# A change to a kernel

A Trainium2 kernel in raw Bass. Each change is traced through the code before it is run; then its result is given, and at the end why.

## The inputs

The reference program's inputs, by name, type and shape:

~~~text
x: float32 [32, 64, 128]
ctx_1024: float32 [32, 1601, 128]
L0_xattn_qkv_w: float32 [384, 128]
L0_xattn_qkv_b: float32 [384]
L0_xattn_sa_out_w: float32 [128, 128]
L0_xattn_sa_out_b: float32 [128]
L0_xattn_in_proj_w: float32 [384, 128]
L0_xattn_in_proj_b: float32 [384]
L0_xattn_mha_out_w: float32 [128, 128]
L0_xattn_mha_out_b: float32 [128]
L0_xattn_lin1_w: float32 [512, 128]
L0_xattn_lin1_b: float32 [512]
L0_xattn_lin2_w: float32 [128, 512]
L0_xattn_lin2_b: float32 [128]
L0_xattn_ln1_g: float32 [128]
L0_xattn_ln1_b: float32 [128]
L0_xattn_ln2_g: float32 [128]
L0_xattn_ln2_b: float32 [128]
L0_xattn_ln3_g: float32 [128]
L0_xattn_ln3_b: float32 [128]
L0_attn_wq: float32 [128, 128]
L0_attn_w_down: float32 [128, 64]
L0_attn_wk_up: float32 [64, 128]
L0_attn_wv_up: float32 [64, 128]
L0_attn_wo: float32 [128, 128]
L0_ffn_gate_weight: float32 [32, 128]
L0_ffn_e_score_correction_bias: float32 [32]
L0_ffn_experts_gate_up: float32 [32, 128, 128]
L0_ffn_experts_down: float32 [32, 128, 64]
L0_ffn_shared_gate_w: float32 [128, 128]
L0_ffn_shared_up_w: float32 [128, 128]
L0_ffn_shared_down_w: float32 [128, 128]
L1_xattn_W_Q: float32 [128, 128]
L1_xattn_b_Q: float32 [128]
L1_xattn_W_K: float32 [128, 128]
L1_xattn_b_K: float32 [128]
L1_xattn_W_V: float32 [128, 128]
L1_xattn_b_V: float32 [128]
L1_xattn_W_O: float32 [128, 128]
L1_xattn_b_O: float32 [128]
L1_attn_Wq: float32 [128, 128]
L1_attn_bq: float32 [128]
L1_attn_Wk: float32 [128, 128]
L1_attn_bk: float32 [128]
L1_attn_Wv: float32 [128, 128]
L1_attn_bv: float32 [128]
L1_attn_Wo: float32 [128, 128]
L1_attn_bo: float32 [128]
L1_attn_Ws1: float32 [128, 64]
L1_attn_bs1: float32 [64]
L1_attn_Ws2: float32 [64, 1]
L1_attn_bs2: float32 [1]
L1_ffn_W_in: float32 [2040, 128]
L1_ffn_b_in: float32 [2040]
L1_ffn_W_out: float32 [128, 2040]
~~~

## The kernel

This version passes the check below. Parts that the changes do not touch are left out, as marked.

~~~python
from contextlib import ExitStack
import numpy as np
import concourse.bass as bass
from concourse import mybir
ALU = mybir.AluOpType
ACT = mybir.ActivationFunctionType
AX = mybir.AxisListType
F32 = mybir.dt.float32
BF16 = mybir.dt.bfloat16
B, S, D, NK = 32, 64, 128, 1601
N = B * S
CH = 512
NC = N // CH
EPS = 1e-5
MASKED = -1e30
E, EI, TOPK, NG, TOPG = 32, 64, 6, 8, 4
GS = E // NG
ROUTE_SCALE = 2.5
TREES, NODES, INNER, LEAVES = 8, 255, 127, 128
FF = 512
SEL_K = 16
# ... lines 22 to 27 stand in the diff
SLOTS = 4
ORDERS = {
    16: ("M0 K0 K1 H0 H1 P-1 S0 M1 K2 K3 S1 H2 H3 V0 M2 S2 V1 M3 S3 M4 P0 M5 S4 P1 M6 S5 M7 P2 M8 S6 M9 P3 P4 S7 "
         "M10 P5 M11 S8 M12 P6 P7 M13 S9 V2 M14 S10 M15 P8 P9 S11 V3 P10 R0 P11 S12 "),
    8: ("P-1 M0 M1 K0 K1 K2 H0 K3 V0 H1 H2 H3 M2 S0 M3 V1 M4 S1 M5 S2 M6 M7 M8 P0 P1 M9 S3 M10 M11 S4 M12 V2 M13 "
         "S5 M14 S6 V3 M15 P2 P3 P4 R0 P5 ")}
class Attention:
    def __init__(self, name, heads, cross, masked=False, values_k=D):
        self.name, self.H, self.cross, self.masked, self.values_k = name, heads, cross, masked, values_k
        self.d = D // heads
        self.hg = heads // 4
        self.W = heads * S
        per = 32 // (self.d + 1)
        sizes = [2] * 8 if heads == 16 else [1] * 8
        assert max(sizes) <= per
        self.groups, h, v = [], 0, 0
        bases = {}
        col = 0
        for i, n in enumerate(sizes):
# ... lines 47 to 64 stand in the diff
        self.vjobs = [list(range(i, min(i + 4, len(self.tiles)))) for i in range(0, len(self.tiles), 4)]
        self.mjobs = [(u, c0, n) for u in range(4) for c0, n in self.kchunks]
        self.scale = 1.0 / float(np.sqrt(self.d))
        if cross:
            self.score_banks, self.sum_bank, self.work_banks = (3, 3, 4) if self.halved else (4, 4, 3)
            self.stacks = 16 if self.halved else 12
            self.order = [(t[0], int(t[1:])) for t in ORDERS[heads].split()]
            self.number_jobs()
# ... lines 73 to 78 stand in the diff
        def number(*job):
            if job[0] < B:
                self.job_at[job] = range(len(self.owner), len(self.owner) + self.banks_of(job))
                self.owner += [job] * self.banks_of(job)
                self.filled[job] = len(self.job_at)
                self.freed[job] = {}
                for by in self.emptied_by(job):
                    count[by] += 1
                    self.freed[job][by] = count[by]
        for b, kind, n in ((0, "K", 4), (0, "V", 4), (1, "K", 4), (0, "M", len(self.mjobs)), (0, "R", 1)):
# ... lines 89 to 97 left out
    def emptied_by(self, job):
        return {"K": ["act", "dve"], "V": ["act"], "M": ["dve"], "R": ["act", "dve"] if self.halved else ["act"]}[job[1]]
# ... lines 100 to 102 left out
    def emptied_before(self, job):
        need = {}
        for at in self.job_at[job]:
            if at >= self.work_banks:
                for by, n in self.freed[self.owner[at - self.work_banks]].items():
# ... lines 108 to 110 left out
XA0 = Attention("xa0", 8, True)
SA0 = Attention("sa0", 16, False, masked=True, values_k=64)
XA1 = Attention("xa1", 16, True)
# ... lines 114 to 123 left out
W_AT, _o = {}, 0
for _n, _w in W_PARTS:
    W_AT[_n] = (_o, _w)
    _o += _w
W_COLS = _o
# ... lines 129 to 139 left out
def kernel_body(nc, xT, ctxT, wpack, bpack, experts, picks, trees, outT):
    ctx = ExitStack()
    with ctx:
        def sb(name, shape, dt):
            return ctx.enter_context(nc.sbuf_tensor(name, shape, dt))
        sems = {}
        def sem(name):
            if name not in sems:
                sems[name] = ctx.enter_context(nc.semaphore(name))
            return sems[name]
        ps = ctx.enter_context(nc.psum_tensor("ps", [128, 8, 512], F32))
        W = sb("W", [128, W_COLS], F32)
        WB = sb("WB", [128, B_COLS], BF16)
        X = sb("X", [128, N], F32)
        T = sb("T", [128, N], F32)
        ABO = sb("ABO", [128, 8192], F32)
        A = ABO[:, 0:N]
        Bt = ABO[:, N:2 * N]
        C = sb("C", [128, N], F32)
        QS = sb("QS", [128, 4, N], BF16)
        HL = sb("HL", [128, 2, N], BF16)
        HLQ = ABO[:, 2 * N:3 * N].bitcast(BF16).rearrange("p (a n) -> p a n", a=2)
# ... lines 162 to 168 stand in the diff
        BV = sb("BV", [128, 4], F32)
        MX = sb("MX", [128, 2, 32], F32)
        MG = sb("MG", [128, 2, 8], F32)
        MH = sb("MH", [128, 2, 16, 2], BF16)
        epst = sb("epst", [128, 1], F32)
        WARM = sb("WARM", [128, 1], F32)
        DEV = sb("DEV", [128, 16], F32)
        COL = sb("COL", [128, 16], F32)
        DEC = sb("DEC", [128, 2, CH], BF16)
        NSB = sb("NSB", [B, 2, S], BF16)
        def w(name, a=0, b=None, rows=128):
            o, n = W_AT[name]
            return W[0:rows, o + a:o + (n if b is None else b)]
        def wb(name, rows=128):
            o, n = B_AT[name]
            return WB[0:rows, o:o + n]
        def bias(name, rows=128):
            o = W_AT["bias"][0] + BIAS_AT[name]
            return W[0:rows, o:o + 1]
        def ck(t, c):
            return t[:, c * CH:(c + 1) * CH]
        def hi_bank(c):
            return ps[:, 4 + c, :]
        def lo_bank(c):
            return ps[:, c, :]
        def spread(role, eng, call, c, ready):
            spread_s = sem("spread")
            if role == "pe":
                eng.wait_ge(*ready)
                for i in range(4):
                    mm = nc.tensor.matmul(hi_bank(c)[:, i * 128:(i + 1) * 128],
                                          COL[:, 4 * c + i:4 * c + i + 1].broadcast_to([128, 128]), w("ident"),
                                          start=True, stop=True)
                mm.then_inc(spread_s, 1)
            return spread_s, NC * call + 1
        def layernorm(role, eng, call, src, dst, ready, gain=None, shift=None, banks_ready=None):
            mean_s, xc_s, sq_s, var_s, sd_s, rc_s, scaled_s, out_s = (
                sem(f"ln_{k}") for k in ("mean", "centred", "square", "var", "dev", "recip", "scaled", "out"))
            n = call * NC
            rows = call + (call > 0)
            first = NC * rows + 1
            def pe_centre(c):
                if ready is not None:
                    eng.wait_ge(ready[0], ready[1] + c)
                nc.tensor.matmul(lo_bank(c), w("centre"), ck(src, c), start=True, stop=True).then_inc(mean_s, 1)
            def pe_variance(c):
                eng.wait_ge(sq_s, n + c + 1)
                for i in range(4):
                    t = 4 * c + i
                    mm = nc.tensor.matmul(hi_bank(c)[:, i:i + 1], C[:, t * 128:(t + 1) * 128], w("mean", 0, 1),
                                          start=True, stop=True)
                mm.then_inc(var_s, 1)
            def pe_spread(c):
                spread(role, eng, rows, c, (rc_s, n + c + 1))
            def act_square(c):
                eng.wait_ge(mean_s, n + c + 1)
                nc.scalar.activation(ck(C, c), lo_bank(c), ACT.Square).then_inc(sq_s, 1)
            def act_deviation(c):
                eng.wait_ge(var_s, n + c + 1)
                nc.scalar.activation(DEV[:, 4 * c:4 * c + 4], hi_bank(c)[:, 0:4], ACT.Sqrt, bias=epst[:, 0:1]).then_inc(sd_s, 1)
            def act_shift(c):
                eng.wait_ge(scaled_s, n - NC + c + 1)
# ... lines 231 to 234 left out
            def dve_reciprocal(c):
                eng.wait_ge(sd_s, n + c + 1)
                nc.vector.reciprocal(COL[:, 4 * c:4 * c + 4], DEV[:, 4 * c:4 * c + 4]).then_inc(rc_s, 1)
            def dve_scale(c):
                eng.wait_ge(xc_s, n + c + 1)
                eng.wait_ge(sem("spread"), first + c)
# ... lines 241 to 294 left out
        def split_halves(role, eng, call, done, stacked, kind):
            stacked_s = sem(f"halves_{kind}")
            parts, order = (HLQ, (0, 0, 1)) if kind == "q" else (HL, (0, 1, 0))
            if role == "sp":
                eng.wait_ge(done[0], done[1] + NC - 1)
                for g in range(4):
                    for h in range(2):
                        row, c0 = 64 * h, 32 * g + 16 * h
                        if kind == "q":
                            pair = parts[c0:c0 + 16, 0:1, :].broadcast_to([16, 2, N])
                        else:
                            pair = parts[c0:c0 + 16, :, :]
# ... lines 307 to 309 left out
        def project_split(role, eng, call, weights, bname, ready, parts):
            pe_s, hi_s, lo_s = sem("proj_sum"), sem("proj_hi"), sem("proj_lo")
            n = call * NC
            for c in range(NC):
# ... lines 314 to 316 left out
                if role == "act":
                    eng.wait_ge(pe_s, n + c + 1)
                    nc.scalar.activation(ck(parts[:, 0, :], c), lo_bank(c), ACT.Identity,
                                         bias=bias(bname)).then_inc(hi_s, 1)
# ... lines 321 to 328 left out
        def cross_attention(role, eng, att, part, bname, inputs_ready=None, banks_ready=None):
            t, NE = att.name, att.NE
            Oall = (ABO[:, N:N + B * att.NO] if att.H == 8 else ABO[:, 0:B * att.NO]).rearrange("p (b o) -> p b o", b=B)
            s_ctx = [sem(f"cross_ctx{i}") for i in range(3)]
            s_kst = [sem(f"{t}_kst{i}") for i in range(3)]
            freed = {"act": sem("cross_freed_act"), "dve": sem("cross_freed_dve")}
# ... lines 335 to 337 left out
            ready, vones, bv_rows, bv_cols, bv_out = (sem(f"cross_{k}") for k in ("ready", "vones", "bvr", "bvc", "bvo"))
            past = 1 if att is XA1 else 0
            items = B * past
            units = B * XA0.NE * past
            spare = T if past else A
            SUM = att.sum_bank
# ... lines 344 to 354 left out
            def work(job):
                banks = att.banks(job)
                return ps[:, banks[0], :] if len(banks) == 1 else ps[:, banks[0]:banks[1] + 1:banks[1] - banks[0], :]
# ... lines 358 to 369 left out
            def buffer(b, x):
                return unit(b, x) % 4
# ... lines 372 to 379 left out
            def pe_values(b, j):
                job = (b, "V", j)
                banks_free(job)
                for i, tile in enumerate(att.vjobs[j]):
                    k0, n = att.tiles[tile]
                    mm = nc.tensor.matmul(heads_out(work(job)[0:n, i * D:(i + 1) * D]), context(b)[:, k0:k0 + n],
                                          heads(w(f"{t}_v")), start=True, stop=True)
                mm.then_inc(filled, 1)
            def heads_out(x):
                return x.rearrange("p (h e) -> p h e", e=att.d)
            def pe_maxima(b, j):
                job = (b, "M", j)
                g, c0, n = att.mjobs[j]
                if j == 0:
                    eng.wait_ge(qbuilt, items + b + 1)
                    eng.wait_ge(*kst_landed(b))
                banks_free(job)
                if att.halved:
                    for h in range(2):
                        mm = nc.tensor.matmul(work(job)[:, h, 0:n], QW[half[h], b % 3, g * 128:(g + 1) * 128],
                                              KST[half[h], b % 3, g, c0:c0 + n], start=True, stop=True,
                                              tile_position=(64 * h, 0))
                else:
                    mm = nc.tensor.matmul(work(job)[:, 0:n], QW[0:RAW, b % 3, g * 128:(g + 1) * 128],
                                          KST[0:RAW, b % 3, g, c0:c0 + n], start=True, stop=True)
                mm.then_inc(filled, 1)
            def pe_shift_rows(b, j):
                job = (b, "R", j)
                if j == 0:
                    eng.wait_ge(negm, items + b + 1)
                banks_free(job)
                for g in range(4):
                    for h in range(2) if att.halved else (None,):
                        unit_at, row = (g, 96) if h is None else (2 * g + h, 32 + 64 * h)
                        mm = nc.tensor.matmul(work(job)[row:row + 2, g * 128:(g + 1) * 128], MH[:, b % 2, unit_at, :],
                                              wb("ident16"), start=True, stop=True, tile_position=(0, row))
                mm.then_inc(filled, 1)
            def pe_scores(b, x):
                if x == 0:
                    for by in att.freed[(b, "R", 0)]:
# ... lines 420 to 424 left out
                for ti, tile in enumerate(att.exps[x]):
                    k0, n = att.tiles[tile]
                    for g in range(4):
                        if att.halved:
                            for h in range(2):
                                mm = nc.tensor.matmul(out[0:n, h, g * 128:(g + 1) * 128], KST[half[h], b % 3, g, k0:k0 + n],
                                                      QW[half[h], b % 3, g * 128:(g + 1) * 128], start=True, stop=True,
                                                      tile_position=(64 * h, 0))
                        else:
                            mm = nc.tensor.matmul(out[0:n, ti, g * 128:(g + 1) * 128], KST[0:ROWS, b % 3, g, k0:k0 + n],
                                                  QW[0:ROWS, b % 3, g * 128:(g + 1) * 128], start=True, stop=True)
                mm.then_inc(scores, 1)
            def pe_product(b, x):
                if x == 0:
                    eng.wait_ge(*emptied((b, "V", 3), "act"))
# ... lines 440 to 455 stand in the diff
                for r, quad, h0, nh, v0, oc in att.groups:
                    m = nh * (att.d + 1)
                    mm = nc.tensor.matmul(ps[32 * quad:32 * quad + m, SUM, r:r + 1], w(f"{t}_vb", v0, v0 + m),
                                          w("mean", 0, 1), start=True, stop=True, skip_group_check=True,
                                          tile_position=(0, 32 * quad))
                mm.then_inc(bv_rows, 1)
            def pe_value_bias_out():
                eng.wait_ge(bv_cols, past + 1)
                for r in range(2):
                    mm = nc.tensor.matmul(ps[:, SUM, 8:9], w(f"{t}_o", r * D, (r + 1) * D), BV[:, r:r + 1],
                                          start=(r == 0), stop=(r == 1))
                mm.then_inc(bv_out, 1)
            def act_exp(b, x):
                n = att.tiles[att.exps[x][0]][1]
                banks = len(att.exps[x]) * att.W // 512
# ... lines 471 to 473 left out
                nc.scalar.activation(Pb[0:n, buffer(b, x), 0:banks * 512].rearrange("p (a c) -> p a c", a=banks),
                                     score_banks(b, x)[0:n, 0:banks, :], ACT.Exp, scale=att.scale).then_inc(exps, 1)
            def act_keys(b, j):
# ... lines 477 to 481 left out
                nc.scalar.activation(keys(b)[:, 0, c0:c0 + n], work(job)[:, 0:n], ACT.Identity, bias=bias(f"bk{t[-1]}")
                                     ).then_inc(freed["act"], 1)
            def act_values(b, j):
                job = (b, "V", j)
                if j == 0 and b >= 2:
                    eng.wait_ge(pv, units + (b - 1) * NE)
                eng.wait_ge(*filled_with(job))
# ... lines 489 to 496 stand in the diff
                nc.scalar.activation(Oall[:, b, :], ps[:, SUM, 0:att.NO], ACT.Copy).then_inc(oev, 1)
            def act_shift_rows(b):
                job = (b, "R", 0)
                eng.wait_ge(*filled_with(job))
                row = 32 if att.halved else 96
                nc.scalar.activation(QW[row:row + 2, b % 3, :], work(job)[row:row + 2, :], ACT.Copy).then_inc(freed["act"], 1)
            def dve_keys_low(b, j):
# ... lines 504 to 506 left out
                nc.vector.scalar_tensor_tensor(keys(b)[:, 1, c0:c0 + n], work(job)[:, 0:n], bias(f"bk{t[-1]}"),
                                               keys(b)[:, 0, c0:c0 + n], ALU.add, ALU.subtract).then_inc(freed["dve"], 1)
            def dve_maxima(b, j):
# ... lines 510 to 512 left out
                if j == 0 and b >= 2:
                    eng.wait_ge(negm, items + b - 1)
                first, last = att.banks(job)[0], att.banks(job)[-1]
                if last - first > 1:
                    nc.vector.reduce_max(MX[:, b % 2, 2 * j:2 * j + 1], ps[:, first, 0:n], AX.X)
                    nc.vector.reduce_max(MX[:, b % 2, 2 * j + 1:2 * j + 2], ps[:, last, 0:n], AX.X).then_inc(freed["dve"], 1)
                elif att.halved:
                    nc.vector.reduce_max(MX[:, b % 2, 2 * j:2 * j + 2], work(job)[:, :, 0:n], AX.X).then_inc(freed["dve"], 1)
                else:
                    nc.vector.reduce_max(MX[:, b % 2, j:j + 1], work(job)[:, 0:n], AX.X).then_inc(freed["dve"], 1)
            def dve_shift(b):
# ... lines 524 to 530 left out
                eng.wait_ge(mx, 2 * items + 2 * b + 1)
                if b >= 2:
                    eng.wait_ge(*filled_with((b - 2, "R", 0)))
                nc.vector.scalar_tensor_tensor(MH[:, b % 2, 0:att.units, 0], top, -2.0, top, ALU.mult, ALU.add).then_inc(mx, 1)
                eng.wait_ge(mx, 2 * items + 2 * b + 2)
                nc.vector.scalar_tensor_tensor(MH[:, b % 2, 0:att.units, 1], top, -1.0, MH[:, b % 2, 0:att.units, 0],
                                               ALU.mult, ALU.subtract).then_inc(negm, 1)
            def dve_shift_rows(b):
                job = (b, "R", 0)
                eng.wait_ge(*filled_with(job))
                nc.vector.tensor_copy(QW[96:98, b % 3, :], work(job)[96:98, :]).then_inc(freed["dve"], 1)
            def pool_queries(b):
                if b >= 3:
                    eng.wait_ge(scores, units + (b - 2) * NE)
                if b:
                    eng.wait_ge(qbuilt, items + b)
                rows = 64 + HALF if att.halved else RAW
                mask = HM[0:rows, :] if att.halved else wb("hm2", rows=rows)
                nc.gpsimd.tensor_tensor(
                    QW[0:rows, b % 3, :].rearrange("p (g h q) -> p g h q", g=4, h=2),
                    QS[0:rows, :, b * S:(b + 1) * S].unsqueeze(2).broadcast_to([rows, 4, 2, S]),
                    mask.unsqueeze(1).unsqueeze(3).broadcast_to([rows, 4, 2, S]), ALU.mult).then_inc(qbuilt, 1)
            def sp_context(b):
                if b == 2:
                    eng.wait_ge(sem("proj_sum"), NC * (past + 1))
                else:
                    eng.wait_ge(*filled_with((b - 3, "V", len(att.vjobs) - 1)))
# ... lines 558 to 633 left out
            if role == "dve":
                eng.wait_ge(*banks_ready)
                nc.vector.memset(ps[:, SUM, :], 0.0).then_inc(ready, 1)
                eng.wait_ge(bv_rows, past + 1)
                nc.vector.tensor_copy(BV[:, 0:2], ps[:, SUM, 0:2]).then_inc(bv_cols, 1)
                eng.wait_ge(bv_out, past + 1)
                nc.vector.tensor_tensor(BV[:, 2:3], ps[:, SUM, 8:9], bias(bname), ALU.add)
# ... lines 641 to 647 left out
                for b in range(B):
                    for kind, j in att.order:
# ... lines 650 to 653 left out
                        if kind == "R" and att.halved and b + 1 < B:
                            dve_shift_rows(b + 1)
                        if kind == "H" and b + 2 < B:
                            dve_keys_low(b + 2, j)
            if role == "pool":
                eng.wait_ge(*inputs_ready)
                eng.wait_ge(sem("ones_set"), 2 + past)
# ... lines 661 to 669 stand in the diff
                    for kind, j in att.order:
                        if kind == "M" and j == 0 and b + 2 < B:
                            pool_queries(b + 2)
            if role == "sp":
                sp_context(2)
                sp_stack(1)
                sp_context(3)
                for b in range(B):
                    for kind, j in att.order:
                        if kind == "H" and j == 3 and b + 2 < B:
                            sp_stack(b + 2)
                        if kind == "V" and j == 3 and b + 4 < B:
                            sp_context(b + 4)
        def self_attention(role, eng, att, q_stacked, k_stacked, src, banks_ready):
            pairs, kk, rows = B // 2, att.values_k, HALF + 1
            past = 1 if att is SA1 else 0
            Oall = ABO[:, 0:B * att.NO].rearrange("p (b o) -> p b o", b=B)
            filled, mx, negm, qbuilt = (sem(f"self_{k}") for k in ("filled", "mx", "negm", "qbuilt"))
            scores, exps, pv, oev, ready = (sem(f"self_{k}") for k in ("scores", "exps", "pv", "oev", "ready"))
            freed = {"act": sem("self_freed_act"), "dve": sem("self_freed_dve")}
            before = pairs * past
            mask_rows = (sem("mask_rows"), 16 * (4 + 16 * past))
            half = [slice(64 * h, 64 * h + rows) for h in range(2)]
            owner, filled_at, emptied_at, count = [], {}, {}, {"act": 0, "dve": 0}
            emptied_by = {"V": {"dve": 1}, "M": {"dve": 1}, "R": {"act": 1, "dve": 1}}
            first = [("V", 0, 0), ("M", 0, 0), ("M", 0, 1), ("M", 1, 0), ("M", 1, 1), ("R", 0, 0), ("R", 0, 1),
                     ("M", 2, 0), ("M", 2, 1), ("R", 1, 0), ("R", 1, 1)]
            later = [job for p in range(pairs) for job in
                     (("V", p + 1, 0), ("M", p + 3, 0), ("M", p + 3, 1), ("R", p + 2, 0), ("R", p + 2, 1))]
# ... lines 699 to 705 left out
            def work(job):
                return ps[:, 4 + (filled_at[job] - 1) % 4, :]
# ... lines 708 to 720 left out
            def pe_values(p):
                bank_free(("V", p, 0))
                nc.tensor.matmul(work(("V", p, 0))[:, 0:att.NV], src[0:kk, 2 * p * S:(2 * p + 2) * S],
                                 w(f"{att.name}_v", rows=kk), start=True, stop=True).then_inc(filled, 1)
            def pe_maxima(p):
# ... lines 726 to 728 left out
                for u in range(2):
                    for g in range(4):
                        for h in range(2):
                            mm = nc.tensor.matmul(work(("M", p, h))[:, (u * 4 + g) * S:(u * 4 + g + 1) * S],
                                                  queries(p, u)[half[h], g * 128:(g + 1) * 128],
                                                  KSA[half[h], g, tokens(p, u)], start=True, stop=True,
                                                  tile_position=(64 * h, 0))
                mm.then_inc(filled, 2)
            def pe_shift_rows(p):
                eng.wait_ge(negm, before + p + 1)
                for u in range(2):
                    bank_free(("R", p, u))
                    for g in range(4):
                        for h in range(2):
                            row = 32 + 64 * h
                            mm = nc.tensor.matmul(work(("R", p, u))[row:row + 2, g * 128:(g + 1) * 128],
                                                  MH[:, p % 2, h * 8 + u * 4 + g, :], wb("ident16"),
                                                  start=True, stop=True, tile_position=(0, row))
                    mm.then_inc(filled, 1)
            def pe_scores(p):
# ... lines 749 to 753 left out
                for g in range(4):
                    for u in range(2):
                        for h in range(2):
                            mm = nc.tensor.matmul(
                                ps[64 * u:64 * u + 64, h, g * 128:(g + 1) * 128], KSA[half[h], g, tokens(p, u)],
                                queries(p, u)[half[h], g * 128:(g + 1) * 128],
                                start=True, stop=True, skip_group_check=True, tile_position=(64 * h, 64 * u))
                mm.then_inc(scores, 1)
            def pe_product(p):
                eng.wait_ge(*emptied(("V", p, 0), "dve"))
# ... lines 764 to 778 stand in the diff
                    eng.wait_ge(pv, before + p - 1)
                eng.wait_ge(scores, before + p + 1)
                nc.scalar.activation(Pb[:, p % 2, :], ps[:, 0:2, :].rearrange("p a c -> p (a c)"), ACT.Exp, scale=att.scale
                                     ).then_inc(exps, 1)
            def act_shift_rows(p):
                for u in range(2):
                    eng.wait_ge(*filled_with(("R", p, u)))
                    nc.scalar.activation(queries(p, u)[32:34, :], work(("R", p, u))[32:34, :], ACT.Copy
                                         ).then_inc(freed["act"], 1)
            def act_output(p):
                eng.wait_ge(pv, before + p + 1)
                nc.scalar.activation(Oall[:, 2 * p:2 * p + 2, :], ps[:, 2:4, 0:att.NO], ACT.Copy).then_inc(oev, 1)
            def dve_values(p):
# ... lines 792 to 799 stand in the diff
                for h in range(2):
                    eng.wait_ge(*filled_with(("M", p, h)))
                    nc.vector.reduce_max(MX[:, p % 2, 8 * h:8 * h + 8],
                                         work(("M", p, h)).rearrange("p (a c) -> p a c", a=att.units), AX.X
                                         ).then_inc(freed["dve"], 1)
            def dve_shift(p):
                for h in range(2):
# ... lines 807 to 810 left out
                nc.vector.scalar_tensor_tensor(MH[:, p % 2, :, 0], top, -2.0, top, ALU.mult, ALU.add).then_inc(mx, 1)
                eng.wait_ge(mx, before + p + 1)
                nc.vector.scalar_tensor_tensor(MH[:, p % 2, :, 1], top, -1.0, MH[:, p % 2, :, 0],
                                               ALU.mult, ALU.subtract).then_inc(negm, 1)
            def dve_shift_rows(p):
                for u in range(2):
                    eng.wait_ge(*filled_with(("R", p, u)))
                    nc.vector.tensor_copy(queries(p, u)[96:98, :], work(("R", p, u))[96:98, :]).then_inc(freed["dve"], 1)
            def pool_queries(p):
                if p >= 4:
                    eng.wait_ge(scores, before + p - 3)
                for u in range(2):
                    if before + p + u:
                        eng.wait_ge(qbuilt, 2 * before + 2 * p + u)
                    nc.gpsimd.tensor_tensor(
                        queries(p, u)[0:64 + rows, :].rearrange("p (g h q) -> p g h q", g=4, h=2),
                        QS[0:64 + rows, :, tokens(p, u)].unsqueeze(2).broadcast_to([64 + rows, 4, 2, S]),
                        HM[0:64 + rows, :].unsqueeze(1).unsqueeze(3).broadcast_to([64 + rows, 4, 2, S]), ALU.mult
# ... lines 829 to 861 left out
            if role == "dve":
                eng.wait_ge(*banks_ready)
                nc.vector.memset(ps[:, 2:4, :].rearrange("p a c -> p (a c)"), 0.0).then_inc(ready, 1)
# ... lines 865 to 873 left out
                for p in range(pairs):
                    if p + 1 < pairs:
                        dve_values(p + 1)
                    if p + 3 < pairs:
                        dve_maxima(p + 3)
                        dve_shift(p + 3)
                    if p + 2 < pairs:
# ... lines 881 to 886 stand in the diff
                    pool_queries(p)
        def attention_out(role, eng, att, call, wname, den, bname, dst, residual):
            t = att.name
# ... lines 890 to 980 stand in the diff
                                             "an", "o", "out")}
            root = float(np.sqrt(np.float32(D)))
            for c in range(NC):
                if role == "pe":
                    eng.wait_ge(ready[0], ready[1] + c)
                    nc.tensor.matmul(lo_bank(c), w("c_q"), ck(T, c), start=True, stop=True).then_inc(s["q"], 1)
                    nc.tensor.matmul(hi_bank(c), w("c_k"), ck(T, c), start=True, stop=True).then_inc(s["k"], 1)
                if role == "act":
                    eng.wait_ge(s["q"], c + 1)
                    nc.scalar.activation(ck(A, c), lo_bank(c), ACT.Identity, bias=bias("c_bq")).then_inc(s["qev"], 1)
                if role == "dve":
                    eng.wait_ge(s["qev"], c + 1)
                    eng.wait_ge(s["k"], c + 1)
                    nc.vector.scalar_tensor_tensor(ck(A, c), hi_bank(c), bias("c_bk"), ck(A, c),
                                                   ALU.add, ALU.mult).then_inc(s["prod"], 1)
            for c in range(NC):
                if role == "pe":
                    eng.wait_ge(s["prod"], c + 1)
                    nc.tensor.matmul(lo_bank(c), w("c_v"), ck(T, c), start=True, stop=True).then_inc(s["v"], 1)
                    for i in range(4):
                        t = 4 * c + i
                        mm = nc.tensor.matmul(hi_bank(c // 2 * 2)[:, t % 8:t % 8 + 1], A[:, t * 128:(t + 1) * 128],
                                              w("ones", 0, 1), start=True, stop=True)
                    if c % 2:
                        mm.then_inc(s["s"], 1)
                if role == "act":
                    eng.wait_ge(s["v"], c + 1)
                    nc.scalar.activation(ck(Bt, c), lo_bank(c), ACT.Identity, bias=bias("c_bv")).then_inc(s["vev"], 1)
            for h in range(2):
                cols = slice(8 * h, 8 * h + 8)
                if role == "dve":
# ... lines 1012 to 1015 left out
                    nc.vector.scalar_tensor_tensor(COL[:, cols], hi_bank(2 * h)[:, 0:8], root, DEV[:, cols],
                                                   ALU.mult, ALU.subtract).then_inc(s["rel"], 1)
# ... lines 1018 to 1020 left out
            for h in range(2):
                cols = slice(8 * h, 8 * h + 8)
                if role == "dve":
                    eng.wait_ge(s["e"], h + 1)
                    nc.vector.reciprocal(DEV[:, cols], COL[:, cols]).then_inc(s["rec"], 1)
                    eng.wait_ge(s["rec"], h + 1)
                    nc.vector.tensor_tensor(COL[:, cols], COL[:, cols], DEV[:, cols], ALU.mult).then_inc(s["p"], 1)
            for c in range(NC):
                spread_s, first = spread(role, eng, 1, c, (s["p"], c // 2 + 1))
            for c in range(NC):
                if role == "dve":
                    eng.wait_ge(s["vev"], c + 1)
                    eng.wait_ge(spread_s, first + c)
                    nc.vector.tensor_tensor(ck(A, c), ck(Bt, c), hi_bank(c), ALU.mult).then_inc(s["an"], 1)
                if role == "pe":
                    eng.wait_ge(s["an"], c + 1)
                    nc.tensor.matmul(lo_bank(c), w("c_o"), ck(A, c), start=True, stop=True).then_inc(s["o"], 1)
            for c in range(NC):
                if role == "dve":
                    eng.wait_ge(s["o"], c + 1)
                    nc.vector.scalar_tensor_tensor(ck(A, c), lo_bank(c), bias("c_bo"), ck(T, c),
                                                   ALU.add, ALU.add).then_inc(s["out"], 1)
            return s["out"], 1
        def dense_ff(role, eng, ready):
            s = {k: sem(f"ff_{k}") for k in ("h", "relu", "y", "out")}
            nf = FF // D
            for f in range(nf + 1):
                for c in range(NC):
                    buf = Bt if f % 2 == 0 else C
                    if f < nf:
# ... lines 1051 to 1057 left out
                        if role == "act":
# ... lines 1059 to 1061 left out
                            nc.scalar.activation(ck(buf, c), hi_bank(c), ACT.Relu,
                                                 bias=bias(f"l1b{f}")).then_inc(s["relu"], 1)
# ... lines 1064 to 1082 left out
        def rotary(role, eng, call, wname, rows, srcT, ready, parts):
# ... lines 1084 to 1086 left out
            nb = CH // S
# ... lines 1088 to 1117 left out
        def moe_stage(role, eng, ready):
# ... lines 1119 to 1141 left out
            if role == "pe":
                for c in range(NC):
                    eng.wait_ge(ready[0], ready[1] + c)
                for t in range(NT):
                    mm = nc.tensor.matmul(ps[:, 0, t * E:(t + 1) * E], T[:, t * 128:(t + 1) * 128], w("gate"),
# ... lines 1147 to 1207 left out
            def up(sweep, item, slot, cc):
# ... lines 1209 to 1216 left out
                if slot is None:
                    nc.tensor.matmul(ps[:, 2 + cc, :], ew(slot, 0), x, start=True, stop=True)
                    mm = nc.tensor.matmul(ps[:, 4 + cc, :], ew(slot, 1), x, start=True, stop=True)
                else:
# ... lines 1221 to 1226 left out
                    mm = nc.tensor.matmul(ps[:, 6 + cc, :], HL[0:2 * E, 1, slot * 128:(slot + 1) * 128],
# ... lines 1228 to 1258 left out
            def dve_item(sweep, item, shared=False):
                for cc in range(2):
# ... lines 1261 to 1264 left out
                    ins = nc.vector.tensor_tensor(h, ps[:, 4 + cc, :], Pb[:, 0, cc * CH:(cc + 1) * CH], ALU.mult)
                    if not shared:
                        ins.then_inc(s["mid"], 1)
                        eng.wait_ge(s["mid"], unit(sweep, item, cc) + 1 - 2 * (sweep + 1))
                        ins = nc.vector.tensor_tensor(h, h, ps[:, 6 + cc, :], ALU.mult)
# ... lines 1270 to 1332 left out
        def tree_stage(role, eng, ready):
# ... lines 1334 to 1374 left out
            def act_tree(sweep, tree, slot):
                for cc in range(2):
# ... lines 1377 to 1380 left out
                    nc.scalar.activation(Pb[0:INNER, cc, 0:CH], ps[0:INNER, 2 + cc, :], ACT.Silu,
                                         bias=biases(slot, 0, INNER))
# ... lines 1383 to 1559 left out
        block = ctx.enter_context(nc.Block())
# ... lines 1561 to 1573 left out
        def _(eng):
            res, s = program("sp", eng)
            stored = sem("stored")
# ... lines 1577 to 1582 left out
    for r, quad, h0, nh, v0, oc in att.groups:
# ... lines 1584 to 1592 left out
    for r, quad, h0, nh, v0, oc in att.groups:
# ... lines 1594 to 1597 left out
def _denominators(att):
    pick = np.zeros((128, 2, 32), np.float32)
    spread = np.zeros((4, 32, 2, D), np.float32)
    for r, quad, h0, nh, v0, oc in att.groups:
# ... lines 1602 to 1619 left out
def kernel(**inputs):
# ... lines 1621 to 1669 left out
    pair = (np.arange(D) % d) // 2
# ... lines 1671 to 1682 left out
    ms = np.zeros((128, 8), z)
    for r, quad, h0, nh, v0, oc in SA0.groups:
# ... lines 1685 to 1743 left out
    rows = np.arange(RAW) % 32
# ... lines 1745 to 1761 left out
~~~

## The check

Each version is built for the chip and then run in the instruction-level simulator with its race detector on. The run must end, and the outputs must be finite and agree with the reference within bounds. A version can fail by a data race, a semaphore race, a deadlock, NaN or inf, wrong values, a read of memory that it has not written, or a refusal by the build. The simulator fills memory that was never written with NaN and refuses most reads of bytes that still belong to an earlier tile.

## Change 1, to the kernel above

~~~diff
--- before.py
+++ after.py
@@ -22,6 +22,7 @@
 RAW = 96
 ROWS = 98
 HALF = 50
+PAD = 9
 TILE = 128
 KTILES = [(t * TILE, min(TILE, NK - t * TILE)) for t in range(-(-NK // TILE))]
 BIG = 3e38
@@ -47,18 +48,18 @@
             r, quad = divmod(i, 4)
             if r not in bases:
                 bases[r] = col
-                col += n * S
+                col += S
             self.groups.append((r, quad, h, n, v, bases[r]))
             h += n
             v += n * (self.d + 1)
-        self.bases = bases
         self.NV, self.NO = v, col
-        self.blocks = [sizes[0], sizes[4]]
         self.tiles = KTILES if cross else [(0, S)]
         per_exp = 1024 // self.W
         self.exps = [list(range(i, min(i + per_exp, len(self.tiles)))) for i in range(0, len(self.tiles), per_exp)]
         self.NE = len(self.exps)
         self.units = heads // 2
+        self.pair = sizes[0]
+        self.rows = self.pair * (self.d + 1)
         self.halved = heads == 16
         q4 = 402
         self.kchunks = [(c * q4, min(q4, NK - c * q4)) for c in range(4)] if cross else []
@@ -73,6 +74,18 @@
             self.late = sum(1 for kind, j in self.order if kind == "P" and j < 0)
     def columns(self, head):
         return (head // 2 % 2 * 8 + head // 4 * 2 + head % 2) * S if self.halved else head * S
+    def products(self):
+        return [(r, i, quad, h0 + i, v0 + i * (self.d + 1) + (h0 // 2 * PAD if self.pair == 2 else 0), oc)
+                for r in range(2) for i in range(self.pair)
+                for gr, quad, h0, nh, v0, oc in self.groups if gr == r]
+    def stored(self, values):
+        if self.pair == 1:
+            return values[:, :, 0:self.NV].rearrange("p t (h e) -> p t h e", h=self.H)
+        return values[:, :, 0:8 * 3 * PAD].rearrange("p t (g i e) -> p t g i e", g=8, i=3)[:, :, :, 0:3:2, :]
+    def split(self, x, tiles):
+        if self.pair == 1:
+            return x.rearrange("p (t h e) -> p t h e", t=tiles, h=self.H)
+        return x.rearrange("p (t g i e) -> p t g i e", t=tiles, g=8, i=2)
     def number_jobs(self):
         self.job_at, self.filled, self.freed, self.owner = {}, {}, {}, []
         count = {"act": 0, "dve": 0}
@@ -162,7 +175,7 @@
         CT = sb("CT", [128, 2, NK], F32)
         KST = sb("KST", [128, 3, 4, NK], BF16)
         KSA = KST[:, :, :, :].rearrange("p a g k -> p (a g k)")[:, 0:4 * N].rearrange("p (g n) -> p g n", g=4)
-        V = sb("V", [128, 2, len(KTILES), 144], F32)
+        V = sb("V", [128, 2, len(KTILES), 8 * 3 * PAD], F32)
         QW = sb("QW", [128, 8, 8 * S], BF16)
         HM = sb("HM", [128, 2], BF16)
         Pb = sb("Pb", [128, 4, 1024], F32)
@@ -440,16 +453,17 @@
                     if b:
                         eng.wait_ge(oev, items + b)
                     else:
-                        eng.wait_ge(vones, 2 * past + 2)
+                        eng.wait_ge(vones, 2 * past + 2 + (att.pair == 2))
                 eng.wait_ge(exps, units + unit(b, x) + 1)
                 for ti, tile in enumerate(att.exps[x]):
                     _, n = att.tiles[tile]
-                    for r, quad, h0, nh, v0, oc in att.groups:
-                        m = nh * (att.d + 1)
+                    for r, i, quad, head, v0, oc in att.products():
+                        m = att.rows
+                        p0 = ti * att.W + att.columns(head)
                         mm = nc.tensor.matmul(
-                            ps[32 * quad:32 * quad + m, SUM, oc:oc + nh * S], V[0:n, b % 2, tile, v0:v0 + m],
-                            Pb[0:n, buffer(b, x), ti * att.W + att.columns(h0):ti * att.W + att.columns(h0) + nh * S],
-                            start=(tile == 0 and r == 0), stop=(tile == len(att.tiles) - 1),
+                            ps[32 * quad:32 * quad + m, SUM, oc:oc + S], V[0:n, b % 2, tile, v0:v0 + m],
+                            Pb[0:n, buffer(b, x), p0:p0 + S],
+                            start=(tile == 0 and r == 0 and i == 0), stop=(tile == len(att.tiles) - 1),
                             skip_group_check=True, tile_position=(0, 32 * quad))
                 mm.then_inc(pv, 1)
             def pe_value_bias():
@@ -489,8 +503,8 @@
                 ts = att.vjobs[j]
                 n = att.tiles[ts[0]][1]
                 nc.scalar.activation(
-                    V[0:n, b % 2, ts[0]:ts[0] + len(ts), 0:att.NV].rearrange("p t (h e) -> p t h e", h=att.H)[:, :, :, 0:att.d],
-                    work(job)[0:n, 0:len(ts) * D].rearrange("p (t h e) -> p t h e", t=len(ts), h=att.H),
+                    att.stored(V[0:n, b % 2, ts[0]:ts[0] + len(ts), :])[..., 0:att.d],
+                    att.split(work(job)[0:n, 0:len(ts) * D], len(ts)),
                     ACT.Copy).then_inc(freed["act"], 1)
             def act_output(b):
                 eng.wait_ge(pv, units + (b + 1) * NE)
@@ -661,9 +675,11 @@
                 for u in range(2):
                     if u:
                         eng.wait_ge(vones, 2 * past + 1)
-                    nc.gpsimd.memset(V[:, u, :, 0:att.NV].rearrange("p t (h e) -> p t h e", h=att.H)[:, :, :, att.d],
-                                     1.0).then_inc(vones, 1)
-                eng.wait_ge(vones, 2 * past + 2)
+                    nc.gpsimd.memset(att.stored(V[:, u, :, :])[..., att.d], 1.0).then_inc(vones, 1)
+                if att.pair == 2:
+                    nc.gpsimd.memset(V[:, :, :, :].rearrange("p u t (g i e) -> p (u t g) i e", g=8, i=3)[:, :, 1, :],
+                                     0.0).then_inc(vones, 1)
+                eng.wait_ge(vones, 2 * past + 2 + (att.pair == 2))
                 pool_queries(0)
                 pool_queries(1)
                 for b in range(B):
@@ -764,15 +780,16 @@
                 if p:
                     eng.wait_ge(oev, before + p)
                 else:
-                    eng.wait_ge(ready, past + 1)
+                    eng.wait_ge(ready, 2 * past + 2)
                 eng.wait_ge(exps, before + p + 1)
-                for r, quad, h0, nh, v0, oc in att.groups:
-                    m = nh * (att.d + 1)
+                for r, i, quad, head, v0, oc in att.products():
                     for u in range(2):
                         mm = nc.tensor.matmul(
-                            ps[32 * quad:32 * quad + m, 2 + u, oc:oc + nh * S], V[64 * u:64 * u + 64, p % 2, 0, v0:v0 + m],
-                            Pb[64 * u:64 * u + 64, p % 2, att.columns(h0):att.columns(h0) + nh * S],
-                            start=(r == 0), stop=True, skip_group_check=True, tile_position=(64 * u, 32 * quad))
+                            ps[32 * quad:32 * quad + att.rows, 2 + u, oc:oc + S],
+                            V[64 * u:64 * u + 64, p % 2, 0, v0:v0 + att.rows],
+                            Pb[64 * u:64 * u + 64, p % 2, att.columns(head):att.columns(head) + S],
+                            start=(r == 0 and i == 0), stop=(i == att.pair - 1), skip_group_check=True,
+                            tile_position=(64 * u, 32 * quad))
                 mm.then_inc(pv, 1)
             def act_exp(p):
                 if p >= 2:
@@ -792,8 +809,10 @@
                 eng.wait_ge(*filled_with(("V", p, 0)))
                 if p >= 2:
                     eng.wait_ge(pv, before + p - 1)
-                nc.vector.tensor_tensor(V[:, p % 2, 0, 0:att.NV], work(("V", p, 0))[:, 0:att.NV], w(f"{att.name}_vb"),
-                                        ALU.add).then_inc(freed["dve"], 1)
+                by_head = [x.rearrange("p (g i e) -> p g i e", g=8, i=2)
+                           for x in (work(("V", p, 0))[:, 0:att.NV], w(f"{att.name}_vb"))]
+                nc.vector.tensor_tensor(att.stored(V[:, p % 2, 0:1, :])[:, 0], by_head[0], by_head[1], ALU.add
+                                        ).then_inc(freed["dve"], 1)
             def dve_maxima(p):
                 if p >= 2:
                     eng.wait_ge(negm, before + p - 1)
@@ -881,6 +900,8 @@
                         dve_shift_rows(p + 2)
             if role == "pool":
                 eng.wait_ge(*q_stacked)
+                nc.gpsimd.memset(V[:, :, 0, :].rearrange("p u (g i e) -> p u g i e", g=8, i=3)[:, :, :, 1, :], 0.0
+                                 ).then_inc(ready, 1)
                 eng.wait_ge(*mask_rows)
                 eng.wait_ge(sem("half_mask"), 6 * 16)
                 for p in range(pairs):
@@ -890,91 +911,85 @@
             Oall = (ABO[:, N:N + B * att.NO] if att.H == 8 else ABO[:, 0:B * att.NO]).rearrange(
                 "p (b o) -> p b o", b=B)
             outputs = (sem("cross_oev"), B * (1 + (att is XA1))) if att.cross else (sem("self_oev"), B // 2 * (1 + (att is SA1)))
-            scaled_s, sel_s, den_s, rec_s, own_s, spread_s, on_s, pe_s, out_s = (
-                sem(f"ao_{k}") for k in ("scaled", "sel", "den", "rec", "own", "spread", "on", "pe", "out"))
+            den_s, rec_s, spread_s, on_s, pe_s, out_s = (
+                sem(f"ao_{k}") for k in ("den", "rec", "spread", "on", "pe", "out"))
             nb = CH // S
             n = call * NC
-            more = sum(att.blocks) - 2
-            sel_before = NC * sum(sum(a.blocks) - 2 for a in (XA0, SA0, XA1)[:call])
-            ms, quad = W_AT["m_sel"][0], W_AT["quad"][0]
-            flat = CT[:, :, :].rearrange("p a n -> p (a n)")
-            REC = flat[:, 0:CH]
-            def own(c):
-                return flat[:, (c + 1) * CH:(c + 2) * CH]
-            def sel(r, c):
-                return ck(C, c) if r == 0 else Pb[:, c // 2, c % 2 * CH:(c % 2 + 1) * CH]
-            def bank(r, c):
-                return lo_bank(c) if r == 0 else hi_bank(c)
-            def block(r, h, c):
-                return Oall[:, nb * c:nb * (c + 1), att.bases[r] + h * S:att.bases[r] + (h + 1) * S]
-            def by_item(x):
-                return x.rearrange("p (b q) -> p b q", b=nb)
-            for c in range(NC):
-                if role == "act":
-                    if c == 0:
-                        eng.wait_ge(*outputs)
-                    for r in range(2):
-                        nc.scalar.activation(by_item(sel(r, c)), block(r, 0, c), ACT.Copy,
-                                             scale=1.0 if att.H == 8 else W[:, ms + 4 * r:ms + 4 * r + 1]
-                                             ).then_inc(scaled_s, 1)
-                if role == "dve":
-                    done = 0
-                    for r in range(2):
-                        for h in range(1, att.blocks[r]):
-                            if h == 1:
-                                eng.wait_ge(scaled_s, 2 * (n + c) + r + 1)
-                            else:
-                                eng.wait_ge(sel_s, sel_before + c * more + done)
-                            nc.vector.scalar_tensor_tensor(
-                                by_item(sel(r, c)), block(r, h, c), W[:, ms + 4 * r + h:ms + 4 * r + h + 1],
-                                by_item(sel(r, c)), ALU.mult, ALU.add).then_inc(sel_s, 1)
-                            done += 1
-                if role == "pe":
-                    eng.wait_ge(scaled_s, 2 * (n + c) + 2)
-                    if more:
-                        eng.wait_ge(sel_s, sel_before + (c + 1) * more)
-                    for r in range(2):
-                        mm = nc.tensor.matmul(ps[32 * c:32 * c + 32, 4, :], w(den, r * 32, r * 32 + 32), sel(r, c),
-                                              start=(r == 0), stop=(r == 1), tile_position=(0, 32 * c))
-                    mm.then_inc(den_s, 1)
+            DEN = hi_bank(3)
+            REC = CT[:, 0, 0:CH]
+            def normal(r, c):
+                return Pb[:, c, r * CH:(r + 1) * CH]
+            def spread_at(r, c, g):
+                a = r * 256 + g % 2 * 128
+                return lo_bank(c % 2 * 2 + g // 2)[:, a:a + 128]
+            def part(c):
+                return slice(c * 128, (c + 1) * 128)
+            def pe_denominators(c):
+                for r in range(2):
+                    for g in range(4):
+                        items = Oall[:, nb * c + 2 * g:nb * c + 2 * g + 2, r * S:(r + 1) * S]
+                        mm = nc.tensor.matmul(DEN[32 * g:32 * g + 32, part(c)], w(den, r * 32, r * 32 + 32), items,
+                                              start=(r == 0), stop=(r == 1), skip_group_check=True, tile_position=(0, 32 * g))
+                mm.then_inc(den_s, 1)
+            def pe_spread(c):
+                eng.wait_ge(rec_s, n + c + 1)
+                if c >= 2:
+                    eng.wait_ge(on_s, n + c - 1)
+                a = W_AT[den][0] + 64
+                for r in range(2):
+                    for g in (0, 2, 1, 3):
+                        mm = nc.tensor.matmul(spread_at(r, c, g), W[32 * g:32 * g + 32, a + r * D:a + (r + 1) * D],
+                                              REC[32 * g:32 * g + 32, part(c)], start=True, stop=True,
+                                              tile_position=(32 * g, 0))
+                mm.then_inc(spread_s, 1)
+            def pe_projection(c):
+                eng.wait_ge(on_s, n + c + 1)
+                for r in range(2):
+                    mm = nc.tensor.matmul(hi_bank(c), w(wname, r * D, (r + 1) * D), normal(r, c),
+                                          start=(r == 0), stop=(r == 1))
+                mm.then_inc(pe_s, 1)
+            def dve_reciprocal(c):
+                eng.wait_ge(den_s, n + NC)
+                nc.vector.reciprocal(REC[:, part(c)], DEN[:, part(c)]).then_inc(rec_s, 1)
+            def dve_normalise(c):
+                eng.wait_ge(spread_s, n + c + 1)
+                both = ps[:, c % 2 * 2:c % 2 * 2 + 2, :]
+                nc.vector.tensor_tensor(Pb[:, c, :].rearrange("p (r a i q) -> p r a i q", r=2, a=2, q=S),
+                                        Oall[:, nb * c:nb * (c + 1), :].rearrange("p (a i) (r q) -> p r a i q", a=2, r=2),
+                                        both.rearrange("p a (r i q) -> p r a i q", r=2, q=S), ALU.mult).then_inc(on_s, 1)
+            def dve_out(c):
+                eng.wait_ge(pe_s, n + c + 1)
+                if bname is None:
+                    ins = nc.vector.tensor_tensor(ck(dst, c), hi_bank(c), ck(residual, c), ALU.add)
+                else:
+                    shift = BV[:, 2:3] if att.cross else bias(bname)
+                    ins = nc.vector.scalar_tensor_tensor(ck(dst, c), hi_bank(c), shift, ck(residual, c), ALU.add, ALU.add)
+                ins.then_inc(out_s, 1)
+            if role == "pe":
+                eng.wait_ge(*outputs)
+                for c in range(NC):
+                    pe_denominators(c)
+                pe_spread(0)
+                pe_spread(1)
+                pe_projection(0)
+                pe_spread(2)
+                pe_projection(1)
+                pe_spread(3)
+                pe_projection(2)
+                pe_projection(3)
             if role == "dve":
-                eng.wait_ge(den_s, n + NC)
-                nc.vector.reciprocal(REC, ps[:, 4, :]).then_inc(rec_s, 1)
-            if role == "act":
-                eng.wait_ge(rec_s, call + 1)
-                for c in range(NC):
-                    nc.scalar.activation(own(c), REC, ACT.Copy, scale=W[:, quad + c:quad + c + 1]).then_inc(own_s, 1)
-            def spread_heads(c):
-                eng.wait_ge(own_s, n + c + 1)
-                for r in range(2):
-                    nc.tensor.matmul(bank(r, c), w(den, 64 + r * D, 64 + (r + 1) * D), own(c),
-                                     start=True, stop=True).then_inc(spread_s, 1)
-            if role == "pe":
-                spread_heads(0)
-            for c in range(NC):
-                if role == "pe":
-                    if c + 1 < NC:
-                        spread_heads(c + 1)
-                    for r in range(2):
-                        eng.wait_ge(on_s, 2 * (n + c) + r + 1)
-                        mm = nc.tensor.matmul(lo_bank(c), w(wname, r * D, (r + 1) * D), sel(r, c),
-                                              start=(r == 0), stop=(r == 1))
-                    mm.then_inc(pe_s, 1)
-            for c in range(NC + 1):
-                if role == "dve" and c < NC:
-                    for r in range(2):
-                        eng.wait_ge(spread_s, 2 * (n + c) + r + 1)
-                        nc.vector.tensor_tensor(sel(r, c), sel(r, c), bank(r, c), ALU.mult).then_inc(on_s, 1)
-                if role == "dve" and c > 0:
-                    p = c - 1
-                    eng.wait_ge(pe_s, n + p + 1)
-                    if bname is None:
-                        ins = nc.vector.tensor_tensor(ck(dst, p), lo_bank(p), ck(residual, p), ALU.add)
-                    else:
-                        shift = BV[:, 2:3] if att.cross else bias(bname)
-                        ins = nc.vector.scalar_tensor_tensor(ck(dst, p), lo_bank(p), shift, ck(residual, p),
-                                                             ALU.add, ALU.add)
-                    ins.then_inc(out_s, 1)
+                dve_reciprocal(0)
+                dve_reciprocal(1)
+                dve_normalise(0)
+                dve_reciprocal(2)
+                dve_normalise(1)
+                dve_out(0)
+                dve_reciprocal(3)
+                dve_normalise(2)
+                dve_out(1)
+                dve_normalise(3)
+                dve_out(2)
+                dve_out(3)
             return out_s, n + 1
         def diagonal_attention(role, eng, ready):
             s = {k: sem(f"dg_{k}") for k in ("q", "k", "v", "qev", "prod", "s", "top", "rel", "e", "rec", "vev", "p",
~~~

### Trace

1. Hunks in order.
 - PAD = 9.
 - Each group now takes S output columns; `bases` and `blocks` go, `pair` and `rows` come.
 - New helpers `products`, `stored`, `split`.
 - V grows from 144 to 216 columns per tile.
 - Cross `pe_product` issues one matmul per head, and its `vones` count changes.
 - `act_values` writes through the strided view.
 - Pool ones memsets use the view, plus a zero memset for pair 2.
 - Self `pe_product` waits `ready` at 2*past+2 and issues per head.
 - `dve_values` uses the view; pool gains a zero memset that increments `ready`.
 - `attention_out` is rewritten: DEN in bank 7, spreads in banks 0-3, projections in banks 4-7, results in Pb, REC in CT.

2. V layout, 16 heads: d=8, rows=18. Group k has v0=18k, h0=2k, so the product start is 18k + 9i + 9k = 27k + 9i. For i=0 it reads [head0, gap], for i=1 [gap, head1]. The last read is 7*27+9+18=216, the row length. `stored` takes i=0 and i=2 of each 27. With 8 heads, rows=17, the PAD term is 0 and the old 136-column view remains. The indices agree.

3. Do gap bytes get written before the first read? In XA1, pool zeroes `[:, :, 1, :]` over both buffers and all 13 tiles, then `vones` stands at 2 (XA0) + 3 = 5; the wait is 2*1+2+1=5. XA0 waits 2. Both totals need every increment up to that point, so no other mix meets them. In self attention pool zeroes tile 0 of both buffers, and that is the only tile read.

4. `ready` in self: DVE memset +1, pool memset +1. SA0 waits 2, SA1 waits 4. SA1's pool increment sits behind its own `q_stacked`, so it cannot fill SA0's count. The zero memset overwrites V bytes last read by the previous attention's PE products; `q_stacked` depends on that attention's output. The memset and `dve_values` touch disjoint bytes (i=1 against i=0,2).

5. Accumulation bits. Cross, tile 0: r=0,i=0 starts in quads 0-3, clearing bank SUM per quadrant. r=0,i=1 adds onto the same 64 columns. r=1,i=0 writes oc=64 with clear bits, so it overwrites; i=1 adds. Middle tile: all add. Tile 12 has n=65 and stops. The added term from the gap is 0 times a finite probability. Self uses bank 2+u with row tile 64u, one bank per row tile, with the same start rule. Partitions 18-31 of each quadrant keep the earlier memset or bias values, which are finite. Score columns: `columns(h0+1)` is `columns(h0)+S`, since h0 is even. Correct.

6. Operand shapes. `dve_values`: stored gives [128,8,2,9], both inputs the same from 144 columns. `act_values`: out [n,4,8,2,8] and in [n,512] split 4,8,2,8. That is four free dims, but t and g merge (216=8*27), leaving three. `dve_normalise` carries [128,2,2,4,64]. Pb is contiguous; Oall has strides 64,512,128,1, with a and i merging to 8 of 128; PSUM has 256,512,64,1, with i and q merging to 256. The Trainium skill, "DVE: scalar operands, raw-bit mode, write accounting and state across instructions", names a two-tensor layout of three 3-D patterns. Each operand can be put in three dims by itself; whether the builder folds them is not printed. A refusal stays possible.

7. `attention_out` semaphores. PE: spread0 (rec 1), spread1 (rec 2), proj0 (on 1), spread2 (rec 3, on 1), proj1 (on 2), spread3 (rec 4, on 2), proj2, proj3 (on 4). DVE: rec0, rec1, norm0, rec2, norm1, out0, rec3, norm2, out1, norm3, out2, out3. Norm0 needs spread0, which needs rec0. Out0 needs proj0, which needs norm0. Norm2 needs spread2, which needs rec2 and norm0. Norm3 needs spread3, whose rec3 is already issued. There is no cycle. Each of these semaphores gains NC per call, matching n=call*NC.

8. Banks. Denominators use row tile 0 and column tile g in bank 7, each chunk in its own 128 columns. A later start clears bits only, and finished data remains. `dve_reciprocal` waits for all four chunks, so no PE write meets its read. Projection 3 overwrites bank 7 only after on_s n+4, behind rec3 in DVE order. Spread 2 reuses banks 0,1 after norm0, spread 3 banks 2,3 after norm1. Earlier ACT reads of the sum and score banks precede `outputs`, which PE waits for.

9. Do spread matmuls from different row tiles meet in one bank? Order g=0,2,1,3 gives banks A,B,A,B for c=0, with row tiles 0,64,32,96, all on columns 0-127 of the array. Row tiles 0 and 32 both write bank 0 with no wait between them. The Trainium skill, "PSUM — Partial Sum Buffer", says such writes can collide on silicon and are software's duty. The alternation separates neighbours only. PE still starts and completes matmuls in order, and the byte ranges are disjoint (0-127 against 128-255, r=1 from 256). Whether the simulator's detector models row-tile overlap is not shown. This is the chief risk for B.

10. Values. Quadrant g of DEN chunk c holds items 8c+2g and 8c+2g+1. The spread uses W rows 32g with REC rows 32g. The host array `spread` has a leading 4, one copy per quadrant, and the old full-K form needed those copies too. Output lands in bank g//2, offset (g%2)*128, matching a=g//2, i=(g%2)*2. The 32 pick columns per quadrant are unchanged, so no new zero denominator appears.

11. Aliasing. REC sits where it did. Pb is last read by products, which precede `outputs`. Oall is now read by norm2 and norm3 after out0 and out1. The dst argument is in omitted lines. If it is A under a 16-head Oall at 0, out c writes 512c while reads of chunk c end at 1024(c+1), already done. For XA0, Oall starts at N, clear of A. X and T are separate. Only Bt would be harmed, and no printed line points there. A following layernorm writes lo banks after norm3, and hi bank c after out c.

12. Space: V adds 2*13*72*4=7488 bytes per partition. W_COLS is not printed, so the total cannot be formed.

13. Weighing: layouts, counts, bits and waits close. The riskiest new access is the four-row-tile spread into two banks; its data order is closed by `eng.wait_ge(on_s, n + c - 1)` and PE program order, though not its silicon overlap. Behind it come operand dims and space at build. The forecast is a pass, with B and H as the leading alternatives.

Verdict before the run: it passes the check (chance of passing: 68 in 100).

### Result

The version failed with a data race.

~~~text
PsumBankConflict: PSUM bank conflict (core 0): PE WRITE(ps) and the earlier PE WRITE(ps) both use PSUM bank 0, partitions 0-31, and nothing orders them: the earlier instruction is PE instruction #6343 and engine PE is only synchronized with PE instructions through #6342. PSUM collision: two Tensor Engine matmuls from different row tiles (stationary operands at SBUF partitions 0 and 32, tiling mode 32x128) write the same PSUM bank quadrant (partitions 0-127 and 0-127) without ordering. The PE array runs different row tiles of one tiling mode concurrently; on trn2 this is NRT error 1004 (PSUM_COLLISION) at 4 or more fp32 columns per matmul and silently wrong sums at 1-2 columns.
Prior Instruction I-8038 :  PE Matmult wait:S[ao_rec]>=1 out=[dt.float32@ps_set:[[4096, 128], [1, 128]]] in=[dt.float32@CT_set:[[3202, 32], [1, 128]], dt.float32@W_set+1821:[[6782, 32], [1, 128]]] start_tensor_calc=True stop_tensor_calc=True tile_size=(32, 128) tile_position=(0, 0) 
Current Instruction I-8040 :  PE Matmult out=[dt.float32@ps_set+128:[[4096, 128], [1, 128]]] in=[dt.float32@CT_set+102464:[[3202, 32], [1, 128]], dt.float32@W_set+218845:[[6782, 32], [1, 128]]] start_tensor_calc=True stop_tensor_calc=True tile_size=(32, 128) tile_position=(32, 0) 
~~~

## Trying a fix

Step 9 found it: I-8038 (row tile 0) and I-8040 (row tile 32) are `pe_spread(0)` for g=0 and g=1, both in bank 0. PE must await g=0,2 before g=1,3; one bank per row tile would lose the two chunk buffers.

~~~diff
--- before.py
+++ after.py
@@ -937,10 +937,13 @@
                     eng.wait_ge(on_s, n + c - 1)
                 a = W_AT[den][0] + 64
-                for r in range(2):
-                    for g in (0, 2, 1, 3):
-                        mm = nc.tensor.matmul(spread_at(r, c, g), W[32 * g:32 * g + 32, a + r * D:a + (r + 1) * D],
-                                              REC[32 * g:32 * g + 32, part(c)], start=True, stop=True,
-                                              tile_position=(32 * g, 0))
-                mm.then_inc(spread_s, 1)
+                for odd in range(2):
+                    if odd:
+                        eng.wait_ge(spread_s, 2 * (n + c) + 1)
+                    for r in range(2):
+                        for g in (odd, odd + 2):
+                            mm = nc.tensor.matmul(spread_at(r, c, g), W[32 * g:32 * g + 32, a + r * D:a + (r + 1) * D],
+                                                  REC[32 * g:32 * g + 32, part(c)], start=True, stop=True,
+                                                  tile_position=(32 * g, 0))
+                    mm.then_inc(spread_s, 1)
             def pe_projection(c):
                 eng.wait_ge(on_s, n + c + 1)
@@ -953,5 +956,5 @@
                 nc.vector.reciprocal(REC[:, part(c)], DEN[:, part(c)]).then_inc(rec_s, 1)
             def dve_normalise(c):
-                eng.wait_ge(spread_s, n + c + 1)
+                eng.wait_ge(spread_s, 2 * (n + c) + 2)
                 both = ps[:, c % 2 * 2:c % 2 * 2 + 2, :]
                 nc.vector.tensor_tensor(Pb[:, c, :].rearrange("p (r a i q) -> p r a i q", r=2, a=2, q=S),
~~~

Each bank now sees one row tile before the wait and the other after it. The waits `2 * (n + c) + 1` on PE and `2 * (n + c) + 2` on DVE match two increments per chunk, and every later increment follows on PE, so no count can mix. Chunks c and c+2 stay separated by `on_s`. The remaining risk is a second fault behind the first, in later calls or values, since the run stopped at call 0. Chance of passing: 82 in 100.

The patched version passed the check.

The pass confirms that one completion wait between the two row-tile pairs of a chunk clears the conflict, and no second fault shows; the patched version was not run on a chip. It cures the fault. Two increments per chunk fit both changed waits. It gives up the overlap of row tiles 0 and 64 with 32 and 96, and keeps the two chunk buffers. A separate bank for each row tile is another place to mend.

## Why change 1 failed

The deciding rule is in the message and in the Trainium skill's "PSUM — Partial Sum Buffer": different row tiles of one tiling mode may not write one bank × quadrant concurrently, and software must order them.

A chip would be harmed: at 128 columns the page reports error 1004, measured from 4 fp32 columns up. The original kernel was safe because `spread_heads` used the whole contraction of `own(c)`, with no row tiles.

The trace in hindsight. Step 9 found the exact pair of row tiles with no wait, then weakened it: "PE still starts and completes matmuls in order, and the byte ranges are disjoint". Neither counts. The skill's PSUM page makes the bank × quadrant the unit, and its TensorE page has matmuls of different row tiles overlap even though they start and end in program order. The printed `g // 2` and `tile_position=(32 * g, 0)` were enough to forecast B.

Step 13 then offered `eng.wait_ge(on_s, n + c - 1)` as the closing line. That wait orders PE behind a DVE read of an earlier chunk and says nothing about the eight matmuls inside one call; for c=0 it is not even issued. Program order was the only other support.

The build refusals left open in steps 6 and 12 did not occur: the patched version keeps the enlarged V and the same operands in `dve_normalise`, and it builds.

To carry over. When a change splits a matmul into row tiles with `tile_position=(32 * g, 0)`, list for each matmul its row tile, bank and output quadrants. Two different row tiles of one tiling mode in one bank × quadrant need a completion wait or an explicit drain between them, or separate banks; disjoint columns and issue order do not suffice.
